# A change to a kernel

A Trainium2 kernel in Tile for eight cores. Each change is traced through the code before it is run; then its result is given, and at the end why.

## The inputs

From the reference program:

~~~python
kernel_name = 'mk_decoder_postln_d1_seqx_r4_b69df2'
~~~

The reference program's inputs, by name, type and shape, before any split over the cores:

~~~text
x: bfloat16 [4, 1024, 256]
ctx_1024: bfloat16 [4, 77, 256]
L0_attn_Wq: bfloat16 [256, 256]
L0_attn_bq: bfloat16 [256]
L0_attn_Wk: bfloat16 [256, 64]
L0_attn_bk: bfloat16 [64]
L0_attn_Wv: bfloat16 [256, 64]
L0_attn_bv: bfloat16 [64]
L0_attn_Wo: bfloat16 [256, 256]
L0_attn_bo: bfloat16 [256]
L0_xattn_Wq: bfloat16 [256, 256]
L0_xattn_bq: bfloat16 [256]
L0_xattn_Wk: bfloat16 [256, 256]
L0_xattn_bk: bfloat16 [256]
L0_xattn_Wv: bfloat16 [256, 256]
L0_xattn_bv: bfloat16 [256]
L0_xattn_Wo: bfloat16 [256, 256]
L0_xattn_bo: bfloat16 [256]
L0_ffn_w1: bfloat16 [1024, 256]
L0_ffn_b1: bfloat16 [1024]
L0_ffn_w2: bfloat16 [256, 1024]
L0_ffn_b2: bfloat16 [256]
~~~

## The kernel

This version passes the check below. Parts that the changes do not touch are left out, as marked.

~~~python
from concourse.libnrt import PhysicalAddress, get_dma_mask_from_physical, logical_to_physical_core_id
import numpy as np
from concourse import mybir, bass
from concourse.masks import make_identity
ALU = mybir.AluOpType
ACT = mybir.ActivationFunctionType
AX = mybir.AxisListType
BF = mybir.dt.bfloat16
F32 = mybir.dt.float32
F16 = mybir.dt.float16
PSUM = bass.MemoryType.PSUM
RG = [list(range(8))]
NK = 77
def input_shard_spec():
    return {
        "x": (("core_a", "core_b"), None, None),
        "ctx_1024": (("core_a", "core_b"), None, None),
    }
def _rope_table():
    inv = (1.0 / 10000.0 ** (np.arange(0, 16, 2, dtype=np.float32) / np.float32(16))).astype(np.float32)
    fr = np.arange(1024, dtype=np.float32)[:, None] * inv[None, :]
    c, s = np.cos(fr).T, np.sin(fr).T
    t = np.concatenate([c, -c, -s, s], 0)
    return np.tile(t, (4, 1)).astype(np.float16)
def _sel():
    d = np.zeros((128, 4, 128), np.float32)
    for g in range(4):
        for rep in range(8):
            for j in range(16):
                d[32 * g + j, g, rep * 16 + j] = 1
                d[32 * g + 16 + j, g, rep * 16 + j] = 1
    return d.reshape(128, 512)
def _selc():
    d = np.zeros((128, 64), np.float32)
    for i in range(128):
        if i % 32 < 16:
            d[i, 16 * (i // 32) + i % 32] = 1
            d[i + 16, 16 * (i // 32) + i % 32] = 1
    return d
def _nblk():
    d = np.zeros((128, 3, 24), np.float32)
    for k in range(3):
        for i in range(128):
            d[i, k, 8 * k + i // 16] = 1
    return d.reshape(128, 72)
def _headmask():
    m = np.zeros((128, 10, 16), np.float32)
    for r in range(16 * NK):
        m[r % 128, r // 128, r // NK] = 1
    return m.reshape(128, 160)
def kernel(tc, ins, outs):
# ... lines 52 to 57 left out
    A = lambda n: ins["L0_attn_" + n]
    X = lambda n: ins["L0_xattn_" + n]
    W = lambda n: ins["L0_ffn_" + n]
# ... lines 61 to 77 left out
    with tc.sbuf_pool(name="const", bufs=1) as cp, \
         tc.tile_pool(name="work", bufs=2) as wk, \
         tc.tile_pool(name="ps", bufs=2, space=PSUM) as ps:
        def T(shape, dt, name, tag=None):
            return cp.tile(shape, dt, name=name, tag=tag or name)
        mp_used = [0]
        def MP(shape, dt, name="m"):
            mp_used[0] += 1
            return ps.tile(shape, dt, name=name, tag="m", bufs=2)
        def SP(shape, dt, name="s"):
            return ps.tile(shape, dt, name=name, tag="s", bufs=2)
        V, S, P, PE = nc.vector, nc.scalar, nc.gpsimd, nc.tensor
# ... lines 90 to 146 left out
        dps = ps.tile([128, 512], F32, name="dps", tag="dps", bufs=1)
        def warm(n, k=1):
            for _ in range(k):
                PE.matmul(dps[:, 0:n], lhsT=dz[:, 0:128], rhs=dz[:, 0:n], start=True, stop=True)
        def permute(eng, dst, src, n):
            s = src.rearrange("p (h j two) -> p h j two", j=8, two=2)
            d = dst.rearrange("p (h a j) -> p h a j", a=4, j=8)
            for a, o in ((0, 0), (1, 1), (2, 1), (3, 0)):
                eng.tensor_copy(d[:, :, a, :], s[:, :, :, o])
        ET = mybir.EngineType
        ms = tc.manual_schedule(engines={ET.Activation, ET.PE, ET.DVE, ET.Pool})
        ms.__enter__()
        i0, i1 = offs["id"][0], offs["ha"][1]
        nc.sync.dma_start(out=xs[:, 0:4, :], in_=xv[:, 0:4, :])
# ... lines 161 to 221 left out
        bcol_p = ps.tile([128, 8], F32, name="bcol_p", tag="o", bufs=1)
# ... lines 223 to 229 left out
        def q_proj(g2):
            qp = SP([128, 2, 512], F32, "qp")
            qps.append(qp)
            for i in range(2):
                g = 2 * g2 + i
                for c in range(2):
                    PE.matmul(qp[:, i, :], lhsT=wqp[:, c, 128 * g:128 * g + 128], rhs=xT[:, c, par_q], start=(c == 0), stop=(c == 1))
        def q_rope(g):
            V.scalar_tensor_tensor(qcs[:, g, :], qps[g // 2][:, g % 2, :], bcol[:, 1 + g:2 + g], rope[:, par_q], op0=ALU.add, op1=ALU.mult)
        def q_split(eng, g):
            for a_ in range(2):
                eng.tensor_scalar(qz[:, g, a_, :], qcs[:, g, :], haf[:, a_:a_ + 1], None, op0=ALU.mult)
        def k_rep(g, hf):
            krp = MP([128, 512], F32, "krp")
            PE.matmul(krp[:], lhsT=sel[:, g, :], rhs=kcs[:, hf * 512:hf * 512 + 512], start=True, stop=True)
            S.copy(krep[:, g, hf * 512:hf * 512 + 512], krp[:])
        def q_square(g2):
            qsq_p = SP([128, 512], F32, "qsq_p")
            for i in range(2):
                PE.matmul(qsq_p[64 * i:64 * i + 64, :], lhsT=selc, rhs=qcs[:, 2 * g2 + i, :], start=True, stop=True, tile_position=(0, 64 * i))
            S.activation(sq[:, g2, :], qsq_p[:], ACT.Square)
# ... lines 251 to 254 left out
        ksq_p = ps.tile([128, 512], F32, name="ksq_p", tag="o", bufs=1)
# ... lines 256 to 265 left out
        nrm_p = ps.tile([24, 512], F32, name="nrm_p", tag="o", bufs=1)
# ... lines 267 to 292 left out
        V.tensor_scalar(cb[:], cb_p[:], -70.0, 70.0, op0=ALU.min, op1=ALU.add)
        ms.__exit__(None, None, None)
        ms = tc.manual_schedule(engines={ET.Activation, ET.PE})
        ms.__enter__()
        P.tensor_scalar(vaug[0:1, 7, 3, 31:32], cb[0:1, :], 0.0, 1.0, op0=ALU.mult, op1=ALU.add)
        P.tensor_copy(bvr[:].rearrange("p (g r d) -> p g r d", g=4, r=4),
# ... lines 299 to 307 left out
        def late_krep():
            for g in range(1, 4):
                k_rep(g, 1)
                yield 4
# ... lines 312 to 331 left out
        def const_row(wmat, col0, brow, dst):
            p = MP([1, 256], F32, "crp")
            for c in range(2):
                PE.matmul(p[:], lhsT=bvc[:, col0 + c:col0 + c + 1], rhs=wmat[:, c, :], start=(c == 0), stop=False)
            PE.matmul(p[:], lhsT=ones[0:1, 0:1], rhs=brow[:], start=False, stop=True)
            V.tensor_copy(dst[:], p[:])
        def transpose_w(name):
            tp = MP([128, 2, 256], BF, "tpw")
            for ci in range(2):
                for co in range(2):
                    PE.transpose(tp[:, ci, 128 * co:128 * co + 128], xw[name][:, co, 128 * ci:128 * ci + 128], ident)
            V.tensor_copy(wT[name][:], tp[:])
# ... lines 344 to 437 left out
        def setup_rows():
            bvc_p = MP([128, 4], F32, "bvc_p")
            for c in range(2):
                PE.matmul(bvc_p[:, c:c + 1], lhsT=bvr[:, 128 * c:128 * c + 128], rhs=ones[0:1, 0:1], start=True, stop=True)
                PE.matmul(bvc_p[:, 2 + c:3 + c], lhsT=xb["bv"][:, 128 * c:128 * c + 128], rhs=ones[0:1, 0:1], start=True, stop=True)
            V.tensor_copy(bvc[:], bvc_p[:])
            yield
            transpose_w("Wo")
            yield
            const_row(wo_n, 0, bo_r, crow)
            yield
            const_row(wT["Wo"], 2, xb["bo"], xcrow)
            yield
            crb = MP([128, 256], F32, "crb")
            PE.matmul(crb[:], lhsT=ones[0:1, 0:128], rhs=crow[:], start=True, stop=True)
            V.tensor_copy(crow_b[:], crb[:])
            yield
            for t in range(4):
                P.tensor_tensor(x_res[:, t, :], x_own[:, t, :], crow_b[:], ALU.add)
        MAGIC = 1536.0
# ... lines 458 to 465 left out
        def quant(eng, dst, src, inv, tmp):
            eng.tensor_scalar(tmp, src, inv, MAGIC, op0=ALU.mult, op1=ALU.add)
            eng.tensor_scalar(dst, tmp, MAGIC, None, op0=ALU.subtract)
        def to_all(dst, src):
            with tc.collective(replica_groups=RG, shared_outs=[dst[:]], sems=1) as cw:
                inc = cw.remote_dma_broadcast_einops(dst[:], src[:], remote_sem=cw.sems[0], repeat="R p f -> S p R f")
                cw.wait_inc(cw.sems[0], inc, acquire=[dst[:]])
# ... lines 473 to 501 left out
        def layer_norm(src, dst, tag, kept=None, fine=False):
            st = wk.tile([128, 6], F32, name="st", tag="st" + tag)
            mv = kept[1] if kept else wk.tile([128, 2], F32, name="mv", tag="mv" + tag)
            V.bn_stats(st[:], src)
            V.bn_aggr(mv[:], st[:])
            ve = kept[2] if kept else wk.tile([128, 2], F32, name="ve", tag="ve" + tag)
            V.tensor_scalar(ve[:, 0:1], mv[:, 1:2], 1e-5, None, op0=ALU.add)
            P.tensor_tensor(ve[:, 1:2], ve[:, 0:1], nhalf[:], ALU.pow)
            yield 2
            if fine:
                yield
            V.tensor_scalar(dst, src, mv[:, 0:1], ve[:, 1:2], op0=ALU.subtract, op1=ALU.mult)
        def transpose_tile(src, dst):
            for _ in transpose_steps(src, dst):
                pass
        def transpose_steps(src, dst):
            tp = MP([128, 2, 128], BF, "ttp")
            for c in range(2):
                PE.transpose(tp[:, c, :], src[:, 128 * c:128 * c + 128], ident)
            yield
            V.tensor_copy(dst, tp[:])
# ... lines 523 to 532 left out
        def proj_ln(on, w, brow, res, dst, tag, kept=None, fine=False):
            oT = wk.tile([128, 2, 128], BF, name="oT", tag="oT" + tag)
            if fine:
                yield from transpose_steps(on, oT[:])
            else:
                transpose_tile(on, oT[:])
            yield
            yp = MP([128, 256], F32, "yp")
            for c in range(2):
                PE.matmul(yp[:], lhsT=oT[:, c, :], rhs=w[:, c, :], start=(c == 0), stop=(c == 1 and brow is None))
            if brow is not None:
                PE.matmul(yp[:], lhsT=ones[0:1, 0:128], rhs=brow[:], start=False, stop=True)
            if fine:
                yield
            r = kept[0] if kept else wk.tile([128, 256], F32, name="r", tag="r" + tag)
            V.tensor_tensor(r[:], yp[:], res, ALU.add)
            if fine == 2:
                yield
            yield from layer_norm(r[:], dst, tag, kept, fine)
        def post_self(t, fine=False):
            op_ = MP([128, 4, 128], BF, "op_")
            for g in range(4):
                PE.transpose(op_[:, g, :], osb[:, g, 128 * t:128 * t + 128], ident)
            if fine:
                yield
            ov = op_[:].rearrange("p g (h d) -> p (g h) d", d=32)
            sm = wk.tile([128, 16], F32, name="sm", tag="sm")
            V.tensor_scalar(sm[:], ov[:, :, 16], 1e-33, None, op0=ALU.max)
            V.reciprocal(rcs[:, t, :], sm[:])
            on = wk.tile([128, 256], BF, name="on", tag="on")
            V.tensor_tensor(on[:].rearrange("p (h d) -> p h d", d=16), ov[:, :, 0:16], rcs[:, t, :].unsqueeze(2).broadcast_to([128, 16, 16]), ALU.mult)
            yield 2
            yield from proj_ln(on, wo_n, None, x_res[:, t, :], x1[:, t, :], "a", fine=fine)
            yield
            yield from (transpose_steps if fine else whole)(x1[:, t, :], x1T[:, :, 128 * t:128 * t + 128])
        def whole(src, dst):
            transpose_tile(src, dst)
            yield from ()
        flags = []
        fl = T([128, 2], F32, "fl")
        def flag_vec():
            V.tensor_reduce(fl[:, 0:1], rcs[:].rearrange("p t h -> p (t h)"), axis=AX.X, op=ALU.max)
            V.tensor_scalar(fl[:, 0:1], fl[:, 0:1], 1e-31, vmx[:], op0=ALU.mult, op1=ALU.max)
            V.tensor_scalar(fl[:, 1:2], fl[:, 0:1], 1.0, None, op0=ALU.is_gt)
        def flag_load():
            fl_p = MP([1, 1], F32, "fl_p")
            PE.matmul(fl_p[:], lhsT=fl[:, 1:2], rhs=onec[:], start=True, stop=True)
            fli = T([1, 1], mybir.dt.int32, "fli")
            V.tensor_copy(fli[:], fl_p[:])
            flags.append(nc.values_load(fli[0:1, 0:1], min_val=0, max_val=128))
        pxs = {}
        def post_cross(t, fine=False):
            px = pxs[t]
            op_ = SP([128, 16, 17], F32, "xo")
            PE.matmul(op_[:], lhsT=px[:, 0, :], rhs=vblk[:, 0].rearrange("p h d -> p (h d)"), start=True, stop=False, skip_group_check=True)
            for u in range(1, 10):
                h0, h1 = hw[u]
                n = min(128, 1232 - 128 * u)
                PE.matmul(op_[:, h0:h1, :], lhsT=px[0:n, u, :], rhs=vblk[0:n, u, h0:h1, :], start=False, stop=(u == 9), skip_group_check=True)
            if fine:
                yield
            rc = rcs[:, 4 + t, :]
            sm = wk.tile([128, 16], F32, name="sm2", tag="sm2")
            V.tensor_scalar(sm[:], op_[:, :, 16], 1e-33, None, op0=ALU.max)
            V.reciprocal(rc, sm[:])
            if fine and t != 3:
                yield
            on = wk.tile([128, 256], BF, name="on2", tag="on2")
            V.tensor_tensor(on[:].rearrange("p (h d) -> p h d", d=16), op_[:, :, 0:16], rc.unsqueeze(2).broadcast_to([128, 16, 16]), ALU.mult)
            yield 2
            if t == 3:
                tail = proj_ln(on, wT["Wo"], xcrow, x1[:, t, :], x2[:, t, :], "b", kept)
                next(tail)
                flag_vec()
                yield
                next(tail)
                flag_load()
                return
            yield from proj_ln(on, wT["Wo"], xcrow, x1[:, t, :], x2[:, t, :], "b", fine=2 if fine else False)
            if fine:
                yield
            V.tensor_reduce(xmx[:, t:t + 1], x2[:, t, :], axis=AX.X, op=ALU.max, apply_absolute_value=True)
            yield
            yield from (transpose_steps if fine else whole)(x2[:, t, :], x2T[:, :, 128 * t:128 * t + 128])
        active = []
        named = {}
        turn = [0]
        def start(name, gen, rank=1):
            named[name] = [gen, turn[0] + 1, rank]
            active.append(named[name])
            active.sort(key=lambda e: e[2])
        def running(name):
            return name in named and named[name] in active
        def drain(name):
            if running(name):
                for _ in named[name][0]:
                    pass
                active.remove(named[name])
        def step(limit, cap=2):
            turn[0] += 1
            mp0 = mp_used[0]
            for ent in [e for e in active if e[1] <= turn[0]][:limit]:
                if mp_used[0] - mp0 >= cap:
                    break
                try:
                    ent[1] = turn[0] + (next(ent[0]) or 1)
                except StopIteration:
                    active.remove(ent)
        class Unit:
            need = ()
            def S(self): pass
            def E(self): pass
            def L(self): pass
        def attn_units(t0, nt, bank_js):
            qa, qb = 128 * t0, 128 * (t0 + nt)
            res = []
            for g in range(4):
                st = {}
                for bi, js in enumerate(bank_js):
                    bank = []
                    for j in js:
                        s = max(qa, 128 * (j // 2) + 64 * (j % 2))
                        bank.append((j, s, qb - s))
                    ncol = sum(n for _, _, n in bank)
                    pts = [None, None]
                    for hp in range(2):
                        u = Unit()
                        d = {}
                        def fS(g=g, hp=hp, bank=bank, d=d):
                            sp = d["sp"] = SP([128, 2, 512], F32, "st")
                            off = 0
                            for (j, s, n) in bank:
                                for h in range(2):
                                    PE.matmul(sp[:, h, off:off + n], lhsT=krep[64 * h:64 * h + 64, g, 128 * j:128 * j + 128],
                                              rhs=qz[64 * h:64 * h + 64, g, hp, s:s + n], start=True, stop=True, tile_position=(64 * h, 0))
                                off += n
                        def fE(hp=hp, bank=bank, d=d, ncol=ncol, pts=pts):
                            pt = wk.tile([128, 2, 512], BF, name="pt", tag="pt", bufs=6)
                            S.activation(pt[:, :, 0:ncol], d["sp"][:, :, 0:ncol], ACT.Exp, bias=cb[:], scale=0.25)
                            off, diag = 0, []
                            for (j, s, n) in bank:
                                if s == 128 * (j // 2) + 64 * (j % 2):
                                    diag.append(off)
                                off += n
                            if len(diag) == 2:
                                gap = diag[1] - diag[0]
                                blk = pt[:, :, diag[0]:diag[0] + 2 * gap].rearrange("p h (k x) -> p h k x", k=2)[:, :, :, 0:64]
                                V.tensor_tensor(blk, blk, mask[:].unsqueeze(1).unsqueeze(1).broadcast_to([128, 2, 2, 64]), ALU.mult)
                            else:
                                for d0 in diag:
                                    V.tensor_tensor(pt[:, :, d0:d0 + 64], pt[:, :, d0:d0 + 64], mask[:].unsqueeze(1).broadcast_to([128, 2, 64]), ALU.mult)
                            pts[hp] = pt
                        def fL(g=g, bi=bi, bank=bank, pts=pts, st=st):
                            if bi == 0:
                                st["o"] = ps.tile([128, 128 * nt], F32, name="o", tag="o", bufs=1)
                            op_ = st["o"]
                            place, off = [], 0
                            for (j, s, n) in bank:
                                place.append((j, s, n, off))
                                off += n
                            for k, (j, s, n, off) in enumerate(sorted(place)):
                                for h in range(4):
                                    PE.matmul(op_[32 * h:32 * h + 32, s - qa:s - qa + n], lhsT=vaug[:, j, g, :],
                                              rhs=pts[h % 2][:, h // 2, off:off + n], start=(bi == 0 and k == 0),
                                              stop=(bi == len(bank_js) - 1 and k == len(bank) - 1),
                                              tile_position=(0, 32 * h), skip_group_check=True)
                            if bi == len(bank_js) - 1:
                                V.tensor_copy(osb[:, g, qa:qb], op_[:])
                                if g == 3 and t0 == 0:
                                    for t in range(t0, t0 + nt):
                                        start(f"post{t}", post_self(t), 0 if t == 3 else 1)
                                        named[f"post{t}"][1] += 3 * (t - t0) - (t == 3)
                        u.S, u.E = fS, fE
                        u.L = fL if hp == 1 else (lambda: None)
                        res.append(u)
            return res
        def cross_units(t):
            res = []
            for u0 in (0, 5):
                un = 5
                u = Unit()
                d = {}
                def fS(u0=u0, un=un, d=d):
                    if u0 == 0:
                        for nm in ("setup_x", "setup_rows", f"post{t}"):
                            drain(nm)
                        pxs[t] = wk.tile([128, 10, 128], BF, name="pxs", tag="pxs")
                    sp = d["sp"] = SP([128, 8, 128], F32, "sx")
                    for k in range(un):
                        for c in range(2):
                            PE.matmul(sp[:, k, :], lhsT=at[:, c, 128 * (u0 + k):128 * (u0 + k) + 128], rhs=x1T[:, c, 128 * t:128 * t + 128], start=(c == 0), stop=(c == 1))
                def fE(u0=u0, un=un, d=d):
                    S.activation(pxs[t][:, u0:u0 + un, :], d["sp"][:, 0:un, :], ACT.Exp, bias=cx[:, 0:1], scale=0.25)
                def fL(u0=u0):
                    if u0 == 5:
                        start(f"pc{t}", post_cross(t))
                u.S, u.E, u.L = fS, fE, fL
                res.append(u)
            return res
        def mix(a, b, at0, every):
            res = []
            b = list(b)
            for i, u in enumerate(a):
                res.append(u)
                if i >= at0 and (i - at0) % every == 0 and b:
                    res.append(b.pop(0))
            return res + b
        c0 = attn_units(0, 3, [[5, 0], [4, 1], [3, 2]])
        c1 = attn_units(3, 1, [[0, 1, 2, 3], [4, 5, 6, 7]])
        units = c0 + mix(c1, cross_units(0) + cross_units(1), 8, 2)
        late_cross = (2,)
        start("late_krep", late_krep(), 0)
        start("setup_x", setup_x(), 0)
        start("setup_rows", setup_rows(), 2)
        LAG = 2
        units[0].S()
        for i in range(len(units) + LAG):
            if i == 4:
                start("setup_ffn", setup_ffn(), 3)
            if i + 1 < len(units):
                units[i + 1].S()
            if i < len(units):
                units[i].E()
            if i >= LAG:
                units[i - LAG].L()
            step(3)
            warm(256)
        ms.__exit__(None, None, None)
        ms = tc.manual_schedule(engines={ET.Activation, ET.PE, ET.DVE, ET.Pool})
        ms.__enter__()
        pc_late = []
        def last_tile():
            yield from post_self(3, True)
            us = cross_units(3)
            for u in us:
                u.S()
            for u in us:
                u.E()
            yield
            yield from post_cross(3, True)
        def fillers():
            left = [e[0] for e in active]
            while left:
                for gen in list(left):
                    try:
                        next(gen)
                        yield
                    except StopIteration:
                        left.remove(gen)
            for t in late_cross:
                us = cross_units(t)
                for u in us:
                    u.S()
                    u.E()
                    yield
                yield
                yield from post_cross(t, True)
        chains = [last_tile(), fillers()]
        while chains:
            for gen in list(chains):
                try:
                    next(gen)
                except StopIteration:
                    chains.remove(gen)
            warm(512)
        ms.__exit__(None, None, None)
        flag = flags[0]
        with tc.If(flag > 0):
            flat = lambda ap: ap.rearrange("p a d -> p (a d)")
            vx_p = MP([NK, 256], F32, "vx_p")
            for c in range(2):
                PE.matmul(vx_p[:], lhsT=ctxT[:, c, :], rhs=wT["Wv"][:, c, :], start=(c == 0), stop=(c == 1))
            vx = T([NK, 256], BF, "vx")
            V.tensor_copy(vx[:], vx_p[:])
            kbr = T([1, 1232], BF, "kbr")
            for p4 in range(4):
                kb_p = MP([1, 308], F32, "kb_p")
                for hf in range(2):
                    PE.matmul(kb_p[:], lhsT=xbq[:, hf:hf + 1], rhs=kbf[:, hf, 308 * p4:308 * p4 + 308], start=(hf == 0), stop=(hf == 1))
                V.tensor_copy(kbr[:, 308 * p4:308 * p4 + 308], kb_p[:])
            with tc.For_i(0, 4) as t:
                t128 = t * 128
                mneg = wk.tile([128, 1024], BF, name="mneg", tag="mneg", bufs=1)
                nc.sync.dma_start(out=mneg[:], in_=band_d[:, bass.ds(1024 - t * 256 - par, 1024)])
                onf = T([128, 256], BF, "onf")
                qst = T([128, 128], BF, "qst")
                kst = T([128, 1024], BF, "kst")
                vst = T([128, 8, 32], BF, "vst")
                with tc.For_i(0, 4) as g:
                    V.tensor_copy(qst[:], flat(qcs[:, bass.ds(g, 1), bass.ds(t128, 128)]))
                    V.tensor_copy(kst[:], flat(krep[:, bass.ds(g, 1), :]))
                    V.tensor_copy(vst[:], vaug[:, :, bass.ds(g, 1), :].rearrange("p j a d -> p j (a d)"))
                    for h in range(4):
                        r0 = 32 * h
                        s_ = SP([128, 1024], F32, "s_f")
                        for hf in range(2):
                            PE.matmul(s_[:, 512 * hf:512 * hf + 512], lhsT=qst[r0:r0 + 32, :],
                                      rhs=kst[r0:r0 + 32, 512 * hf:512 * hf + 512], start=True, stop=True, tile_position=(r0, 0))
                        sm_ = wk.tile([128, 1024], F32, name="sm_f", tag="sm_f", bufs=1)
                        V.tensor_tensor(sm_[:], s_[:], mneg[:], ALU.add)
                        nm = wk.tile([128, 2], F32, name="nm_f", tag="nm_f")
                        V.tensor_reduce(nm[:, 0:1], sm_[:], axis=AX.X, op=ALU.max)
                        V.tensor_scalar(nm[:, 1:2], nm[:, 0:1], -0.25, None, op0=ALU.mult)
                        pe_ = wk.tile([128, 8, 128], BF, name="pe_f", tag="pe_f", bufs=1)
                        S.activation(pe_[:].rearrange("p a b -> p (a b)"), sm_[:], ACT.Exp, bias=nm[:, 1:2], scale=0.25)
                        tp = MP([128, 8, 128], BF, "tp_f")
                        for b in range(8):
                            PE.transpose(tp[:, b, :], pe_[:, b, :], ident)
                        pT = wk.tile([128, 8, 128], BF, name="pT_f", tag="pT_f", bufs=1)
                        V.tensor_copy(pT[:], tp[:])
                        of = MP([128, 32], F32, "of")
                        for b in range(8):
                            PE.matmul(of[:], lhsT=pT[:, b, :], rhs=vst[:, b, :], start=(b == 0), stop=(b == 7))
                        rcf = wk.tile([128, 1], F32, name="rc_f", tag="rc_f")
                        V.reciprocal(rcf[:], of[:, 16:17])
                        V.tensor_scalar(onf[:, bass.ds(g * 64 + 16 * h, 16)], of[:, 0:16], rcf[:], None, op0=ALU.mult)
                x1d = flat(x1[:, bass.ds(t, 1), :])
                for _ in proj_ln(onf, wo_n, None, flat(x_res[:, bass.ds(t, 1), :]), x1d, "a"):
                    pass
                transpose_tile(x1d, x1T[:, :, bass.ds(t128, 128)])
                onx = T([128, 256], BF, "onx")
                for p4 in range(4):
                    sx_ = MP([128, 4, NK], F32, "sx_f")
                    sxf = flat(sx_[:])
                    for c in range(2):
                        PE.matmul(sxf, lhsT=x1T[:, c, bass.ds(t128, 128)], rhs=at[:, c, 308 * p4:308 * p4 + 308], start=(c == 0), stop=False)
                    PE.matmul(sxf, lhsT=ones[0:1, 0:128], rhs=kbr[:, 308 * p4:308 * p4 + 308], start=False, stop=True)
                    mx = wk.tile([128, 3, 4], F32, name="mx_f", tag="mx_f")
                    V.tensor_reduce(mx[:, 0, :], sx_[:], axis=AX.X, op=ALU.max)
                    sd = wk.tile([128, 4, NK], F32, name="sd_f", tag="sd_f")
                    V.tensor_tensor(sd[:], sx_[:], mx[:, 0, :].unsqueeze(2).broadcast_to([128, 4, NK]), ALU.subtract)
                    pxf = wk.tile([128, 4, NK], F32, name="px_f", tag="px_f")
                    S.activation(flat(pxf[:]), flat(sd[:]), ACT.Exp, scale=0.25)
                    V.tensor_reduce(mx[:, 1, :], pxf[:], axis=AX.X, op=ALU.add)
                    V.reciprocal(mx[:, 2, :], mx[:, 1, :])
                    pn = wk.tile([128, 4, NK], BF, name="pn_f", tag="pn_f")
                    V.tensor_tensor(pn[:], pxf[:], mx[:, 2, :].unsqueeze(2).broadcast_to([128, 4, NK]), ALU.mult)
                    tpx = MP([NK, 4, 128], BF, "tpx_f")
                    for i in range(4):
                        PE.transpose(tpx[:, i, :], pn[:, i, :], ident)
                    pTx = wk.tile([NK, 4, 128], BF, name="pTx_f", tag="pTx_f")
                    V.tensor_copy(pTx[:], tpx[:])
                    ox = MP([128, 64], F32, "ox_f")
                    for i in range(4):
                        PE.matmul(ox[:, 16 * i:16 * i + 16], lhsT=pTx[:, i, :], rhs=vx[:, 64 * p4 + 16 * i:64 * p4 + 16 * i + 16], start=True, stop=True)
                    V.tensor_copy(onx[:, 64 * p4:64 * p4 + 64], ox[:])
                x2d = flat(x2[:, bass.ds(t, 1), :])
                for _ in proj_ln(onx, wT["Wo"], xcrow, x1d, x2d, "b", kept):
                    pass
                V.tensor_reduce(xmx[:, bass.ds(t, 1)], x2d, axis=AX.X, op=ALU.max, apply_absolute_value=True)
                transpose_tile(x2d, x2T[:, :, bass.ds(t128, 128)])
        V.tensor_scalar(x2[:, 3, :], kept[0][:], kept[1][:, 0:1], kept[2][:, 1:2], op0=ALU.subtract, op1=ALU.mult)
        V.tensor_reduce(xmx[:, 3:4], x2[:, 3, :], axis=AX.X, op=ALU.max, apply_absolute_value=True)
        xl = T([128, 1], F32, "xl")
        V.tensor_reduce(xl[:], xmx[:], axis=AX.X, op=ALU.max)
        transpose_tile(x2[:, 3, :], x2T[:, :, 384:512])
        x8 = T([128, 8], F32, "x8")
        h8 = T([128, 8], F32, "h8")
        hl = T([128, 1], F32, "hl")
        dg = T([128, 128], F32, "dg")
        magic = T([128, 1], F32, "magic")
        P.memset(magic[:], MAGIC)
        epsb = T([128, 1], F32, "epsb")
        P.memset(epsb[:], 1e-5)
        sqd = T([128, 1], F32, "sqd")
        gld = T([128, 1], F32, "gld")
        def shared_scale(parts, r, w0, w1):
            m = wk.tile([128, 1], F32, name="gm", tag="gm")
            V.tensor_reduce(m[:], parts, axis=AX.X, op=ALU.max)
            warm(512, w0)
            V.tensor_scalar(dg[:], identf[:], m[:], None, op0=ALU.mult)
            mp = MP([128, 128], F32, "gs_m")
            PE.matmul(mp[:], lhsT=over127[:], rhs=dg[:], start=True, stop=True)
            warm(512, w1)
            V.tensor_reduce(r[:, 0:1], mp[:], axis=AX.X, op=ALU.max)
            V.reciprocal(r[:, 1:2], r[:, 0:1])
        with tc.collective(replica_groups=RG, shared_outs=[x8[:], h8[:]] + [e[:] for e in every], sems=6) as cc:
            man = tc.manual_schedule(engines={mybir.EngineType.PE, mybir.EngineType.Activation, mybir.EngineType.DVE})
            man.__enter__()
            S.activation(gld[:], kept[2][:, 1:2], ACT.Gelu)
            inc = cc.remote_dma_broadcast_einops(x8[:], xl[:], remote_sem=cc.sems[0], repeat="R p f -> S p (R f)")
            cc.wait_inc(cc.sems[0], inc, acquire=[x8[:]])
            sx = T([128, 2], F32, "sx")
            shared_scale(x8[:], sx, 3, 4)
            xq = T([128, 2, 512], BF, "xq")
            xqt = T([128, 1024], F16, "xqt")
            quant(V, xq[:].rearrange("p c n -> p (c n)"), x2T[:].rearrange("p c n -> p (c n)"), sx[:, 1:2], xqt[:])
            ss = T([128, 1], F32, "ss")
            V.tensor_tensor(ss[:], sx[:, 0:1], sw[:, 0:1], ALU.mult)
            b1s = T([128, 8], F32, "b1s")
            V.tensor_scalar(b1s[:], b1c[:], ss[:, 0:1], None, op0=ALU.mult)
            hh = T([128, 8, 512], BF, "hh", "qz")
            hm8 = T([128, 9], F32, "hm8")
            P.memset(hm8[:, 8:9], 1e-6)
            for ht in range(8):
                fp = (SP if ht % 4 < 2 else MP)([128, 512], F32, "fp")
                for c in range(2):
                    PE.matmul(fp[:], lhsT=wall[:, ht, 128 * c:128 * c + 128], rhs=xq[:, c, :], start=(c == 0), stop=(c == 1))
                S.activation(hh[:, ht, :], fp[:], ACT.Gelu, bias=b1s[:, ht:ht + 1], scale=ss[:, 0:1])
                V.tensor_reduce(hm8[:, ht:ht + 1], hh[:, ht, :], axis=AX.X, op=ALU.max, apply_absolute_value=True)
            for ht in range(3, 8):
                PE.matmul(dps[:], lhsT=dz[:, 0:128], rhs=hh[:, ht, :], start=True, stop=True)
                warm(512)
            V.tensor_reduce(hl[:], hm8[:], axis=AX.X, op=ALU.max)
            S.activation(sqd[:], sx[:, 0:1], ACT.Sqrt)
            inc = cc.remote_dma_broadcast_einops(h8[:], hl[:], remote_sem=cc.sems[1], repeat="R p f -> S p (R f)")
            cc.wait_inc(cc.sems[1], inc, acquire=[h8[:]])
            sh = T([128, 2], F32, "sh")
            shared_scale(h8[:], sh, 4, 5)
            hq = T([128, 8, 512], BF, "hq", "krep")
            hqt = []
            for t in range(4):
                q = T([128, 8, 128], F16, f"hqt{t}", ("hqt0", "hqt1", "qcs", "osb")[t])
                hqt.append(q)
                src = hh[:, :, 128 * t:128 * t + 128]
                if t == 0:
                    V.tensor_scalar(q[:], src, sh[:, 1:2], MAGIC, op0=ALU.mult, op1=ALU.add)
                elif t == 2:
                    P.tensor_scalar(q[:], src, sh[:, 1:2], MAGIC, op0=ALU.mult, op1=ALU.add)
                else:
                    S.activation(q[:], src, ACT.Identity, bias=magic[:], scale=sh[:, 1:2])
            so = T([128, 1], F32, "so")
            V.tensor_tensor(so[:], sh[:, 0:1], sw[:, 1:2], ALU.mult)
            fp2s = []
            ots = []
            ves = []
            def center(t):
                r = wk.tile([128, 256], F32, name="r3", tag="r3", bufs=4)
                V.scalar_tensor_tensor(r[:], fp2s[t][:], so[:, 0:1], x2[:, t, :], op0=ALU.mult, op1=ALU.add)
                return r
            def moments(r):
                st = wk.tile([128, 6], F32, name="st3", tag="st3", bufs=4)
                mv = wk.tile([128, 2], F32, name="mv3", tag="mv3", bufs=4)
                ve = wk.tile([128, 4], F32, name="ve3", tag="ve3", bufs=4)
                V.bn_stats(st[:], r[:])
                V.bn_aggr(mv[:], st[:])
                S.activation(ve[:, 0:1], mv[:, 1:2], ACT.Sqrt, bias=epsb[:], scale=1.0)
                return mv, ve
            def normed(t, r, mv, ve):
                V.reciprocal(ve[:, 1:2], ve[:, 0:1])
                ot = wk.tile([128, 256], BF, name="ot", tag="ot", bufs=4)
                if t == 3:
                    V.tensor_scalar(ot[:], r[:], mv[:, 0:1], ve[:, 1:2], op0=ALU.subtract, op1=ALU.mult)
                else:
                    V.scalar_tensor_tensor(ve[:, 3:4], mv[:, 0:1], -1.0, ve[:, 1:2], op0=ALU.mult, op1=ALU.mult)
                    S.activation(ot[:], r[:], ACT.Identity, bias=ve[:, 3:4], scale=ve[:, 1:2])
                ots.append(ot)
            for t in range(4):
                if t == 3:
                    r = center(0)
                V.tensor_scalar(hq[:, :, 128 * t:128 * t + 128], hqt[t][:], MAGIC, None, op0=ALU.subtract)
                fp2 = (MP if t % 2 else SP)([128, 256], F32, "fp2")
                fp2s.append(fp2)
                PE.matmul(fp2[:], lhsT=ones[0:1, 0:128], rhs=b2_r[:], start=True, stop=False)
                for ht in range(8):
                    PE.matmul(fp2[:], lhsT=hq[:, ht, 128 * t:128 * t + 128], rhs=wall[:, ht, 256:512], start=False, stop=(ht == 7))
            for t in range(4):
                mv, ve = moments(r)
                rn = center(t + 1) if t < 3 else None
                normed(t, r, mv, ve)
                r = rn
            man.__exit__(None, None, None)
            for arm in tc.SwitchCoreId([mybir.EngineType.Pool], n=512):
                r = arm.logical % 8
                node = [logical_to_physical_core_id(arm.logical - r + q, arm.node_id_4, trn_type="TRN2") for q in range(8)]
# ... lines 998 to 1008 left out
~~~

## The check

Each version is built for the chip and then run in the instruction-level simulator with its race detector on. The run must end, and the outputs must be finite and agree with the reference within bounds. A version can fail by a data race, a semaphore race, a deadlock, NaN or inf, wrong values, a read of memory that it has not written, or a refusal by the build. The simulator fills memory that was never written with NaN and refuses most reads of bytes that still belong to an earlier tile. Tile gives a tile its slot at its first write; tiles of one tag take their slots in the order in which the code first writes them, while other ready work may be reordered; a deadlock over slots is found when the kernel is built.

## Change 1, to the kernel above

~~~diff
--- before.py
+++ after.py
@@ -739,8 +739,8 @@
             return res + b
         c0 = attn_units(0, 3, [[5, 0], [4, 1], [3, 2]])
         c1 = attn_units(3, 1, [[0, 1, 2, 3], [4, 5, 6, 7]])
-        units = c0 + mix(c1, cross_units(0) + cross_units(1), 8, 2)
-        late_cross = (2,)
+        units = c0 + mix(c1, cross_units(0), 8, 2)
+        late_cross = (1, 2)
         start("late_krep", late_krep(), 0)
         start("setup_x", setup_x(), 0)
         start("setup_rows", setup_rows(), 2)
~~~

### Trace

1. The diff has one hunk with two lines.
 - `units = c0 + mix(c1, cross_units(0), 8, 2)`: the two units of `cross_units(1)` leave the main pipeline. Touched: PSUM tag "s" ("sx"), the work tag "pxs" (bufs=2), and the start of `pc1`.
 - `late_cross = (1, 2)`: `fillers()` now handles tile 1 and then tile 2. Touched: `pxs`, tag "s" ("sx", "xo"), tag "m", and the work tags of `post_cross`.

2. Length of `units`. c0 has 4 groups × 3 banks × 2 hp = 24 units; c1 has 4 × 2 × 2 = 16. `cross_units(0)` gives 2. `mix` inserts after i=8 and i=10, so there are 42 units, against 44 before. The loop runs 44 trips, against 46. `step(3)` is therefore called two times fewer, and generators still active go to `fillers()` through `left = [e[0] for e in active]`.

3. Is anything that tile 1 needs lost? `fS` at u0 == 0 drains `"setup_x", "setup_rows", f"post{t}"`. For t=0 this still happens in the main loop, at unit 24+9 = 33, so both setups end there. For t=1 the drain of `post1` now runs inside `fillers()`.

4. Does that `drain` meet a generator that is exhausted or running? `fillers` first loops `while left:` until every leftover generator raises StopIteration. `active` is not emptied, so `running("post1")` may be true; then `for _ in named[name][0]: pass` on a finished generator ends at once and `active.remove` succeeds. If `post1` ended earlier, `running` is false. No generator drains itself, because `fillers` is not in `named`. Closed.

5. Is x1T for tile 1 written before the scores read it? `post1` is started by `fL` at g == 3 of c0, and ends with the transposes into `x1T[:, :, 128:256]`. It is complete by step or by the `left` loop before `cross_units(1)`. `at` comes from `setup_x`, already drained. Closed by program order in `fillers`.

6. Slots of "pxs", bufs=2, in first-write order. Before: tiles 0, 1, then 2 and 3 interleaved. Now: 0 in the main loop; then 3 and 1/2 in the second phase. `last_tile` runs `post_self(3, True)` with several yields (roughly 12), then both S, both E, yield, `post_cross(3)`. `fillers` first finishes leftovers, then tile 1 S,E,yield,S,E,yield,yield, `post_cross(1)`, then tile 2.

7. Can a pxs slot be claimed while its holder still has readers later on PE? Holders: pxs0 is read by `pc0`. `pc0` starts at unit 34's L, trip 36, with seven more trips; any rest is in `left`. Suppose pc0 still sits in `left`: `last_tile` claims pxs3, the second slot. The third, pxs1, is claimed only after `left` empties, so pc0's matmuls are already issued. The fourth, pxs2, is claimed after `post_cross(1)` has ended, so pxs1 is free again. If pxs3 comes third (after pxs0 and pxs1), it takes pxs0's slot, whose reads were issued. If pxs3 comes after pxs2, it takes pxs1's slot, and tile 1's reads precede pxs2. At most two are live. Closed.

8. PSUM tag "s", bufs=2, under a manual order of PE, ACT, DVE and Pool. `last_tile` issues both S before either E: two "sx" tiles, no yield between, so both slots hold sx3a, sx3b. Is an "xo" open then? `fillers` writes `op_` in `post_cross(1, True)`, yields, then reads it twice on V, `sm` and `on`, with a yield between for t=1. If `last_tile` issues its two S in that gap, sx3a takes the other slot and sx3b waits for whichever slot is released first: xo1's, whose release is a V read issued later in the program, or sx3a's, whose release is its own E.

9. Does that wait form a cycle? PE blocks at sx3b at most until V runs `sm`, `reciprocal`, `on`. Those V instructions depend on xo1's matmuls, earlier on PE. On V before them stand only instructions issued by `last_tile` between; the S/E step of `last_tile` puts nothing on V, PE work for sx3b precedes nothing V needs. With bufs=2 and PE, ACT, DVE and Pool manual, the waiting PE matmul depends at most on a V instruction later in trace but on another queue. V can advance, so no cycle. The same gap existed with tile 2.

10. Tag "m", bufs=2: in the second phase both chains hold at most one MP tile across a yield: `ttp` and `yp` with `fine`, `op_` in `post_self`. Two chains, two slots; `warm` uses "dps". Of the `left` generators only one advances per turn; `post1`, `post2`, `pc0` run with fine False, and hold none across yields. The `yp` is read before any yield. Closed.

11. Work tags: "on2", "sm2", "oTb", "rb", "stb", "mvb", "veb" have bufs=2, with tile 3 using `kept` for r, mv and ve. Tile 1 finishes before tile 2, so at most one from each chain is live. Closed.

12. The flag: `flag_vec()` reads all of `rcs[:]`, including row 5 of tile 1, and row 6. 13. Is row 6 written before that read? Turns of `last_tile`:
 - `post_self(3, True)` yields at turns 1 (op_), 2 (on), 3 and 4 (oT), 5 (yp), 6 and 7 (layer_norm), 8 and 9 (x1T).
 - Turn 10 issues S and E.
 - Turn 11 issues the xo matmuls, and turn 12 rc and on2.
 - Turn 13 runs `next(tail)`, then `flag_vec()`.

14. Turns of `fillers` with no leftovers:
 - Tile 1: 1 and 2 (S, E), 3, 4 (xo), 5 (rc), 6 (on), 7 and 8 (oT), 9 (yp), 10 (`fine == 2`), 11 and 12 (layer_norm), 13 (after dst), 14 (xmx), 15 (transposes).
 - Tile 2: begins at 16 and writes `V.reciprocal(rc, sm[:])` on row 6 at turn 20.
 - In the old order tile 2 wrote it at turn 5 plus leftovers, ahead of 13.
 
 Now `flag_vec()` precedes it by seven turns, and any leftover can only widen the gap. V is in the manual engines, so this order is fixed. The creation of `rcs` is left out; among the printed lines only the two reciprocals write it.

15. Forecast: the max in `flag_vec()` reads row 6 of `rcs` before any printed line writes it, on every schedule. That is a read of memory never written, met before any NaN could reach an output. Slots and drains held. The remaining doubt is an unseen initial fill of `rcs`.

Verdict before the run: it reads memory that it has not written, or goes out of bounds (chance of passing: 10 in 100).

### Result

The version read memory that it had not written, or went out of bounds.

~~~text
concourse.bass_interp.WorkerFailure: Worker process crashed during simulation: 1 (exit code 1), 2 (exit code 1), 4 (exit code 1), 5 (exit code 1), 6 (exit code 1), 7 (exit code 1), 8 (exit code 1)
Worker 1 raised RuntimeError: Attempt to read data for sbuf tensor rcs_427 (id: 100) accessed memory that's partially uninitialized
(The other workers' errors are in this exception's `raised`, and on stderr.)
~~~

## Trying a fix

Steps 12 to 14 found this fault: `rcs_427` (id 100) is the `rcs` read by `flag_vec()` while row 6 is unwritten. The repair must place flag computation after both late tiles; the end of the `chains` loop guarantees that for any leftovers.

~~~diff
--- before.py
+++ after.py
@@ -604,8 +604,6 @@
                 tail = proj_ln(on, wT["Wo"], xcrow, x1[:, t, :], x2[:, t, :], "b", kept)
                 next(tail)
-                flag_vec()
                 yield
                 next(tail)
-                flag_load()
                 return
             yield from proj_ln(on, wT["Wo"], xcrow, x1[:, t, :], x2[:, t, :], "b", fine=2 if fine else False)
@@ -796,4 +794,6 @@
                     chains.remove(gen)
             warm(512)
+        flag_vec()
+        flag_load()
         ms.__exit__(None, None, None)
         flag = flags[0]
~~~

Both chains have ended when `flag_vec()` is issued, so `rcs` rows 4 to 7 all precede it on V, and the flag covers all four cross tiles. `fl_p` takes one "m" slot after every chain tile has been read, still before `flags[0]`. The interleaving otherwise stays as built, and the build already accepted it. The remaining risk is a later fault that the early stop hid, in the untested order of tile 1 and tile 2 beside `last_tile`. Chance of passing: 88 in 100.

The patched version passed the check.

The run confirms that the read is gone and that no slot deadlock or race appears in this order; the patched version was not run on a chip. The patch cures the fault and keeps the change whole. It gives up the overlap of `flag_vec()` and `flag_load()` with the chains. `flag_vec()` could also follow `V.reciprocal(rc, sm[:])` of the last tile to write its row. The two hunks were tested only together.

## Why change 1 failed

The rule comes from the printed code: `flag_vec()` reads all of `rcs[:]`, so each `rcs[:, 4 + t, :]` must be written by `V.reciprocal(rc, sm[:])` ahead of it on V. In the passing kernel tile 2 alone came late, and few enough leftovers preceded it.

A chip would be harmed as well: by the code, `fl`, and so `tc.If(flag > 0)`, would depend on stale bytes in place of tile 2's reciprocals. The fallback could be taken needlessly or a needed one missed (not run).

The trace in hindsight. Steps 12 to 14 decided it; the turns 13 and 20 recount correctly.

Step 7 is false in "`pc0` starts at unit 34's L, trip 36, with seven more trips". The cross units stand at 33 and 36, so it starts at unit 36's L, trip 38, with five more trips. Step 6 is false in "roughly 12": `post_self(3, True)` yields nine times, as step 13 counts.

Step 10's "The `yp` is read before any yield" holds only where `fine` is False; with `fine` set, a yield stands between the matmuls into `yp` and its read, as the same step says earlier. The patched version, which keeps the order of the two chains, passed, so no deadlock over slots arose there. Step 14 left open whether an unseen line fills `rcs`; the failing run settles that it was not wholly filled. Leftover counts rest on partly unprinted generators.

To carry over. When work is moved between interleaved generators, find each whole-buffer read in the other generator, such as `rcs[:]` in `flag_vec()`, and count turns to the last row's write against that read.
